# A change to a kernel

A Trainium2 kernel in raw Bass. Each change is traced through the code before it is run; then its result is given, and at the end why.

## The inputs

The reference program's inputs, by name, type and shape:

~~~text
L0_attn_x: float32 [1, 2048, 128]
L0_attn_W1: float32 [256, 128]
L0_attn_b1: float32 [256]
L0_attn_W2: float32 [128, 256]
L0_attn_b2: float32 [128]
L0_attn_Wq: float32 [128, 128]
L0_attn_Wk: float32 [128, 128]
L0_attn_Wv: float32 [128, 128]
L0_attn_Wo: float32 [128, 128]
L0_ffn_w_gate: int32 [384, 128]
L0_ffn_w_up: int32 [384, 128]
L0_ffn_w_down: int32 [128, 384]
L0_c: float32 [1, 128]
L0_wmod: float32 [128, 768]
~~~

## The kernel

This version passes the check below. Parts that the changes do not touch are left out, as marked.

~~~python
from contextlib import ExitStack
import numpy as np
import concourse.bass as bass
from concourse import mybir
F32, BF16, I32 = mybir.dt.float32, mybir.dt.bfloat16, mybir.dt.int32
ALU = mybir.AluOpType
ACT = mybir.ActivationFunctionType
AX = mybir.AxisListType
T, D, H = 2048, 128, 16
DH = D // H
P = 128
NT = T // P
BT = 512
NB = T // BT
TPB = BT // P
GH = 4
NG = H // GH
VW = 2 * DH
PARTS = 3
SHIFT_ROW = 96
HID = 384
NM = HID // P
MH = 2 * D // P
STEPS = NG * NT
EPS, LN_EPS = 1e-6, 1e-5
FFN_SCALE = 1.0 / 127.0
HEADROOM = 48.0
ARENA = 41 * 256
# ... lines 29 to 35 stand in the diff
    def __init__(self, eng, sem, start=0):
        self.eng, self.sem, self.start, self.n = eng, sem, start, 0
    def did(self, ins):
        ins.then_inc(self.sem, 1)
        self.n += 1
    def after(self):
        self.eng.wait_ge(self.sem, self.start + self.n)
def build(nc, x, columns, wmod, fixed, w1t, w2t, w_att, wgt, wut, wdt, out):
    with ExitStack() as ctx:
        def sb(name, shape, dt=F32):
            return ctx.enter_context(nc.sbuf_tensor(name, shape, dt))
        def sem(name):
            return ctx.enter_context(nc.semaphore(name))
        q_scr = nc.dram_tensor("q_scr", (PARTS, D, T), BF16, kind="Internal").ap()
        k_scr = nc.dram_tensor("k_scr", (H, PARTS, DH, T), BF16, kind="Internal").ap()
        shift_scr = nc.dram_tensor("shift_scr", (H, PARTS, T), BF16, kind="Internal").ap()
        w1_sb = sb("w1_sb", [P, MH * P])
        w2_sb = sb("w2_sb", [P, MH, D])
        w_att_sb = sb("w_att_sb", [P, 4, D])
        wk_sb, wv_sb, wq_sb, wo_sb = (w_att_sb[:, i, :] for i in range(4))
        wmod_sb = sb("wmod_sb", [P, 6 * D])
        mod = sb("mod", [P, 6 * D])
        fixed_sb = sb("fixed_sb", [P, P + H])
        ident_sb = fixed_sb[:, 0:P]
        hs_sb = fixed_sb[:, P:P + H]
        ones_bf = sb("ones_bf", [P, T], BF16)
# ... lines 62 to 67 stand in the diff
        mhalf = sb("mhalf", [P, NT])
        wg_f, wu_f = sb("wg_f", [P, HID]), sb("wu_f", [P, HID])
        wd_f = sb("wd_f", [P, NM, D])
        x_tm = sb("x_tm", [P, NT, D])
        K_op = sb("K_op", [P, H, T], BF16)
        Q_op = sb("Q_op", [P, 2 * H * BT], BF16)
        V_op = sb("V_op", [P, NT, H * VW + VW])
        probs = sb("probs", [P, 4, 2 * BT])
        O_sb = sb("O_sb", [P, NG, BT])
        arena = sb("arena", [P, ARENA])
        at = [0]
        def tmp(words, *shape, dt=F32):
            v = arena[:, at[0]:at[0] + words]
            at[0] += words
            assert at[0] <= ARENA
            if dt != F32:
                v = v.bitcast(dt)
            if len(shape) == 2:
                v = v.rearrange("p (a b) -> p a b", a=shape[0])
            return v
        num_T = tmp(BT)
        den_T = tmp(BT)
        over = at[0]
        h_tm = tmp(NT * D, NT, D)
        sp_tm = tmp(NT * D, NT, D)
# ... lines 93 to 110 stand in the diff
        at[0] = over
        rec_T = tmp(BT)
        att_T = tmp(BT)
        junk = tmp(BT)
        x1 = tmp(BT, TPB, D)
        sp1 = tmp(BT, TPB, D)
        sq1 = tmp(BT, TPB, D)
        h2 = tmp(BT, TPB, D)
        h2_T = tmp(BT)
        th = [tmp(BT) for _ in range(NM)]
        gl = [tmp(BT) for _ in range(NM)]
        hid = tmp(NM * BT, NM, BT)
        y = tmp(BT, TPB, D)
        stat = sb("stat", [P, NT, 6])
        mv = sb("mv", [P, NT, 2])
        small = sb("small", [P, 16, NT])
        (rstd, n2, a2, y0, yc, t1, t2, rt, u, ln_u, nmr, dv0, inn, dn, fac, spare) = \
            (small[:, i, :] for i in range(16))
        kmax = sb("kmax", [P, 8])
        ok = sb("ok", [P, 3, NB])
        flag_f = sb("flag_f", [P, 4])
        flag_i = sb("flag_i", [P, 2], I32)
        mx = sb("mx", [P, TPB, H])
        ps = ctx.enter_context(nc.psum_tensor("ps", [P, 8, 512], F32))
        def bank(i):
            return ps[:, i, :]
# ... lines 137 to 143 stand in the diff
        k_stored q_stored v_done kmax_ready bound shift_ready shift_stored K_filled Q_filled Q_loaded ones_ready
        scores exped pv_done o_evac norm wo_ps h2_done h2T_ps h2T_done gate_ps up_ps gate_th
# ... lines 146 to 152 stand in the diff
        o_in = [sem(f"o_in{g}") for g in range(NG)]
        K_loaded = [sem(f"K_loaded{g}") for g in range(NG)]
        def q_slot(s):
            return lambda h: Q_op[:, bass.ds(s * (H * BT) + h * BT, BT)]
        block = ctx.enter_context(nc.Block())
        QUERY_LOADS = PARTS * PARTS + 1
        @block.sync
        def _(sp):
            xt = x.rearrange("(t p) d -> p t d", p=P)
            for b in range(NB):
                sp.dma_start(x_tm[:, TPB * b:TPB * (b + 1), :], xt[:, TPB * b:TPB * (b + 1), :]).then_inc(x_in[b], 16)
            for dst, src in ((fixed_sb[:, :], fixed), (w1_sb[:, :], w1t), (w2_sb[:, :, :], w2t),
                             (w_att_sb[:, :, :], w_att)):
                sp.dma_start(dst, src).then_inc(S["w_in"], 16)
            for dst, src in ((wg_i, wgt), (wu_i, wut), (wd_i, wdt)):
                sp.dma_start(dst, src).then_inc(S["ffn_in"], 16)
# ... lines 169 to 176 stand in the diff
                    sp.dma_start(K_op[PARTS * DH * a:PARTS * DH * (a + 1), GH * g:GH * (g + 1), :], src)\
                        .then_inc(K_loaded[g], 16)
            def load_q(slot, b, loaded):
                q3 = Q_op[:, slot * H * BT:(slot + 1) * H * BT].rearrange("p (h t) -> p h t", h=H)
                tb = slice(b * BT, (b + 1) * BT)
# ... lines 182 to 210 stand in the diff
            def gather(Bk, g):
                sp.wait_ge(S["o_evac"], NG * Bk + g + 1)
                if Bk % NB and g == 0:
                    sp.wait_ge(S["norm"], Bk)
                for j in range(GH):
                    rows = slice(GH * DH * g + DH * j, GH * DH * g + DH * (j + 1))
                    sp.dma_start(num_T[rows, :], O_sb[32 * j:32 * j + DH, g, :]).then_inc(o_in[g], 16)
                    sp.dma_start(den_T[rows, :], O_sb[32 * j + DH:32 * j + 2 * DH, g, :]).then_inc(o_in[g], 16)
            ot = out.rearrange("(t p) d -> p t d", p=P)
            def store(Bk):
                b = Bk % NB
                sp.wait_ge(S["y_ready"], Bk + 1)
                sp.dma_start(ot[:, TPB * b:TPB * (b + 1), :], y).then_inc(S["y_stored"], 16)
            def blocks(p):
                for b in range(NB):
# ... lines 226 to 228 left out
                    if b + 1 < NB:
                        if not p:
                            sp.wait_ge(q_st[b + 1], 16)
                            sp.wait_ge(shift_st[b + 1], 16)
                            sp.wait_ge(S["Q_filled"], 2)
                        sp.wait_ge(S["Q_loaded"], 16 * QUERY_LOADS * (Bk + 1))
# ... lines 235 to 241 stand in the diff
                            store(Bk - 1)
                gather(NB * (p + 1) - 1, NG - 1)
                store(NB * (p + 1) - 1)
                sp.wait_ge(S["y_stored"], 16 * NB * (p + 1))
            blocks(0)
            sp.wait_ge(S["flag_ready"], 1)
            with sp.If(sp.value_load(flag_i[0:1, 0:1], min_val=0, max_val=1)):
                sp.wait_ge(S["max_zero"], 1)
                for b in range(NB):
                    sp.wait_ge(S["max_taken"], NT * GH * b + 1)
# ... lines 252 to 261 stand in the diff
            pool.memset(half[:, :], 0.5).then_inc(S["const_ready"], 1)
            pool.memset(mhalf[:, :], -0.5).then_inc(S["const_ready"], 1)
            pool.memset(V_op[:, :, :], 1.0).then_inc(S["ones_ready"], 1)
            pool.wait_ge(S["const_ready"], 2)
# ... lines 266 to 269 left out
            def fill_k(g):
                hg = slice(GH * g, GH * (g + 1))
                pool.memset(K_op[64:96, hg, :].bitcast(F32), 0.0).then_inc(S["K_filled"], 1)
                pool.wait_ge(S["K_filled"], 2 * g + 1)
                pool.memset(K_op[96:128, hg, :].bitcast(F32), ONE_PAIR).then_inc(S["K_filled"], 1)
                pool.wait_ge(S["K_filled"], 2 * g + 2)
            pool.wait_ge(S["ones_ready"], 1)
# ... lines 277 to 282 stand in the diff
                pool.wait_ge(S["q_lo"], b + 1)
                pool.dma_start(q_scr[:, :, b * BT:(b + 1) * BT].rearrange("a f t -> f a t"), q_parts[b % 2])\
                    .then_inc(q_st[b], 16)
            pool.wait_ge(S["m2_ps"], NB)
            pool.memset(Q_op[64:128, H * BT:2 * H * BT].bitcast(F32), 0.0).then_inc(S["Q_filled"], 1)
# ... lines 288 to 294 stand in the diff
                root(small[:, 3, r4], small[:, 4, r4], mhalf[:, r4], 2 * Bk + 2, "epow_in", "epow_out")
            with pool.Fori(0, NB) as b:
                tail_roots(b)
            pool.wait_ge(S["flag_ready"], 1)
            with pool.If(pool.value_load(flag_i[0:1, 0:1], min_val=0, max_val=1)):
                pool.memset(Q_op[96:128, 0:H * BT].bitcast(F32), 0.0).then_inc(S["max_zero"], 1)
# ... lines 301 to 303 left out
        def _(act):
            act.dma_start(cols[:, 0:6], columns).then_inc(S["c_in"], 16)
            act.dma_start(wmod_sb[:, :], wmod).then_inc(S["wmod_in"], 16)
            act.wait_ge(S["c_in"], 16)
            act.activation(silu_c[:, 0:1], c_c, ACT.Exp, scale=-1.0).then_inc(S["silu_ready"], 1)
            def copy_hT(b):
                act.wait_ge(S["hT_ps"], b + 1)
                act.activation(hT[:, b, :], bank(b % 2), ACT.Identity, bias=mmu_c).then_inc(S["hT_sb"], 1)
            def tanh1(b):
                for m in range(MH):
# ... lines 314 to 323 stand in the diff
            root(rt, spare, 1)
            act.wait_ge(S["stat_ready"], 1)
# ... lines 326 to 336 stand in the diff
            root(dn, inn, 4)
            act.wait_ge(S["ln_in"], 1)
            act.activation(ln_u, u, ACT.Ln).then_inc(S["ln_out"], 1)
# ... lines 340 to 385 stand in the diff
            def block_steps(Bk, tails):
                for j in range(STEPS):
                    for half_ in range(2):
                        u = 2 * j + half_
                        act.wait_ge(S["scores"], Bk * 2 * STEPS + u + 1)
                        act.activation(probs[:, 2 * (j % 2) + half_, :], slot_bank(u % 3), ACT.Exp)\
# ... lines 392 to 397 left out
            def copy_h2(Bk):
                act.wait_ge(S["h2T_ps"], Bk + 1)
                act.activation(h2_T, M_bank, ACT.Identity).then_inc(S["h2T_done"], 1)
            def gate(Bk, m, from_bank):
                act.wait_ge(S["gate_ps"], Bk * NM + m + 1)
                act.activation(th[m], from_bank, ACT.Tanh, scale=0.5).then_inc(S["gate_th"], 1)
            def blocks(p):
# ... lines 405 to 409 left out
                for m in range(NM):
                    gate(last, m, bank(m))
# ... lines 412 to 416 left out
        def _(pe):
            pe.wait_ge(S["mod_ready"], 1)
            pe.wait_ge(S["wmod_in"], 16)
            for i in range(2):
                ins = pe.matmul(bank(6 + i)[:, 0:3 * D], silu_b[:, :], wmod_sb[:, 3 * D * i:3 * D * (i + 1)],
                                start=True, stop=True)
            ins.then_inc(S["pe_mod"], 1)
            pe.wait_ge(S["w_in"], 16 * 4)
            def transposes(src, b, done):
                for t in range(TPB):
                    ins = pe.transpose(bank(b % 2)[:, P * t:P * (t + 1)], src[:, TPB * b + t, :], ident_sb)
                ins.then_inc(S[done], 1)
            def metric_T(b):
                pe.wait_ge(S["h_ready"], b + 1)
                if b >= 2:
                    pe.wait_ge(S["hT_sb"], b - 1)
                transposes(h_tm, b, "hT_ps")
# ... lines 434 to 456 stand in the diff
                if b >= 2:
                    pe.wait_ge(S["vT_sb"], b - 1)
                transposes(sp_tm, b, "vT_ps")
            def k_of(b):
# ... lines 461 to 474 stand in the diff
                ins.then_inc(S["v_ps"], 1)
            def nk(b):
# ... lines 477 to 517 stand in the diff
                g, kt = divmod(j, NT)
                if kt == 0 and start:
                    pe.wait_ge(K_loaded[g], 16 * PARTS)
                queries = q_slot(Bk % 2)
                for half_ in range(2):
# ... lines 523 to 527 left out
                    for i in range(2):
                        h = GH * g + 2 * half_ + i
                        ins = pe.matmul(slot_bank(u % 3)[:, i, :], K_op[:, h, P * kt:P * (kt + 1)], queries(h),
                                        start=True, stop=True)
                    ins.then_inc(S["scores"], 1)
            def product(Bk, j):
# ... lines 534 to 537 left out
                for i in range(GH):
                    h = GH * g + i
                    ins = pe.matmul(O_bank[32 * i:32 * (i + 1), :], V_op[:, kt, VW * h:VW * h + 32],
                                    probs[:, 2 * (j % 2) + i // 2, BT * (i % 2):BT * (i % 2 + 1)],
                                    start=kt == 0, stop=kt == NT - 1, tile_position=(0, 32 * i))
                if kt == NT - 1:
                    ins.then_inc(S["pv_done"], 1)
            def t_wo(Bk):
                pe.wait_ge(S["norm"], Bk + 1)
                for t in range(TPB):
                    ins = pe.matmul(M_bank[:, P * t:P * (t + 1)], att_T[:, P * t:P * (t + 1)], wo_sb,
                                    start=True, stop=True)
                ins.then_inc(S["wo_ps"], 1)
            def t_transpose(Bk):
                pe.wait_ge(S["h2_done"], Bk + 1)
                for t in range(TPB):
                    ins = pe.transpose(M_bank[:, P * t:P * (t + 1)], h2[:, t, :], ident_sb)
                ins.then_inc(S["h2T_ps"], 1)
# ... lines 556 to 564 left out
            def t_down(Bk, to):
                pe.wait_ge(S["glu_done"], Bk * NM + NM)
                for t in range(TPB):
                    for m in range(NM):
                        ins = pe.matmul(to[:, P * t:P * (t + 1)], hid[:, m, P * t:P * (t + 1)], wd_f[:, m, :],
                                        start=m == 0, stop=m == NM - 1)
                ins.then_inc(S["down_ps"], 1)
# ... lines 572 to 587 left out
                        if j == AT_DOWN:
                            t_down(Bk - 1, M_bank)
            def blocks(p):
# ... lines 591 to 596 stand in the diff
                product(last, STEPS - 1)
                t_wo(last)
                t_transpose(last)
                for m in range(NM):
                    t_gate(last, m, bank(m))
                    t_up(last, m, bank(3 + m))
                if p == 0:
                    pe.wait_ge(S["flag_in"], 1)
                    pe.matmul(M_bank[0:1, 0:1], flag_f[:, 0:1], flag_f[:, 1:2], start=True, stop=True)\
                        .then_inc(S["flag_ps"], 1)
# ... lines 607 to 613 stand in the diff
                q_all = q_slot(0)
                with pe.Fori(0, NB) as b:
                    pe.wait_ge(S["max_loaded"], 16 * PARTS * PARTS * (b + 1))
                    for h in range(H):
                        for t in range(TPB):
                            pe.wait_ge(S["max_taken"], b * (H * TPB) + h * TPB + t + 1)
                            for i in range(NB):
                                ins = pe.matmul(bank(i), q_all(h)[:, P * t:P * (t + 1)],
                                                K_op[:, h, BT * i:BT * (i + 1)], start=True, stop=True)
                            ins.then_inc(S["max_scores"], 1)
                    pe.wait_ge(S["max_taken"], (b + 1) * (H * TPB) + 1)
                    for t in range(TPB):
                        ins = pe.transpose(M_bank[0:H, P * t:P * (t + 1)], mx[:, t, :], ident_sb)
                    ins.then_inc(S["max_T"], 1)
                blocks(1)
        @block.vector
        def _(dve):
# ... lines 631 to 633 left out
            def split_shift(c, sf, parts):
                c.after()
                c.did(dve.tensor_copy(parts[:, 0, :], sf))
                c.after()
                c.did(dve.tensor_tensor(sf, sf, parts[:, 0, :], ALU.subtract))
                c.after()
                c.did(dve.tensor_copy(parts[:, 1, :], sf))
                c.after()
                dve.tensor_tensor(parts[:, 2, :], sf, parts[:, 1, :], ALU.subtract).then_inc(S["shift_ready"], 1)
            def newton(dst, rough, a, tmp_):
                vec.did(dve.reciprocal(tmp_, rough))
                vec.after()
                vec.did(dve.scalar_tensor_tensor(tmp_, a, 0.5, tmp_, ALU.mult, ALU.mult))
                vec.after()
                vec.did(dve.scalar_tensor_tensor(dst, rough, 0.5, tmp_, ALU.mult, ALU.add))
# ... lines 649 to 652 left out
            for b in range(NB):
# ... lines 654 to 656 left out
                if b == 1:
                    dve.wait_ge(S["silu_ready"], 1)
# ... lines 659 to 662 left out
                    dve.tensor_scalar(silu_b[:, :], ones_bf[:, 0:P], silu_c[:, 0:1], c_c, ALU.mult, ALU.mult)\
                        .then_inc(S["mod_ready"], 1)
# ... lines 665 to 668 left out
            dve.tensor_scalar(spare, mv[:, :, 1], LN_EPS, None, ALU.add).then_inc(S["root_in"], 1)
            dve.wait_ge(S["pe_mod"], 1)
# ... lines 671 to 679 left out
            dve.scalar_tensor_tensor(nmr, mv[:, :, 0], -1.0, rstd, ALU.mult, ALU.mult).then_inc(S["stat_ready"], 1)
# ... lines 681 to 690 left out
            for b in range(NB):
# ... lines 692 to 695 left out
                dve.tensor_tensor(hb, hb, row3(0, TPB), ALU.add).then_inc(S["h_ready"], 1)
# ... lines 697 to 704 left out
            dve.tensor_scalar(a2, n2, 1.0, EPS, ALU.add, ALU.add).then_inc(S["root_in"], 1)
# ... lines 706 to 711 left out
            dve.scalar_tensor_tensor(t2, yc, 1.0, t1, ALU.add, ALU.mult).then_inc(S["root_in"], 1)
            vec.did(dve.tensor_tensor(dv0, y0, yc, ALU.subtract))
            vec.after()
            dve.wait_ge(S["root_in"], 3)
            vec.did(dve.tensor_tensor(t1, dv0, dv0, ALU.mult))
            vec.after()
            vec.did(dve.tensor_tensor(t1, n2, t1, ALU.subtract))
# ... lines 719 to 723 left out
            dve.tensor_tensor(u, yc, rt, ALU.add).then_inc(S["ln_in"], 1)
            dve.wait_ge(S["root_out"], 4)
            newton(dn, dn, inn, t1)
            vec.did(dve.tensor_scalar(t1, dn, EPS, None, ALU.add))
# ... lines 728 to 731 left out
            vec.did(dve.scalar_tensor_tensor(fac, ln_u, 0.001, fac, ALU.max, ALU.mult))
            vec.after()
            vec.did(dve.tensor_tensor(sp_tm[:, :, 0], dv0, fac, ALU.mult))
            for b in range(NB):
                for t in range(TPB * b, TPB * (b + 1)):
                    ins = dve.tensor_scalar(sp_tm[:, t, 1:D], sp_tm[:, t, 1:D], fac[:, t:t + 1], None, ALU.mult)
                    if t % TPB < TPB - 1:
                        vec.did(ins)
                ins.then_inc(S["v_ready"], 1)
            def metric(b):
                dve.wait_ge(S["m2_sb"], b + 1)
                vec.did(dve.tensor_scalar(g_fm[:, b, :], g_fm[:, b, :], 0.1, eta_c, ALU.mult, ALU.add))
                vec.after()
                vec.did(dve.scalar_tensor_tensor(g_fm[:, b, :], g_fm[:, b, :], -1.0, g_fm[:, b, :],
                                                 ALU.mult, ALU.max))
# ... lines 747 to 818 stand in the diff
                    dve.wait_ge(o_in[g], 16 * 2 * GH * Bk)
                dve.tensor_copy(O_sb[:, g, :], O_bank).then_inc(S["o_evac"], 1)
            TAIL_STEPS = 29
            class Tail:
# ... lines 823 to 825 left out
                def normalise(self):
# ... lines 827 to 829 left out
                    c.did(dve.reciprocal(rec_T, den_T))
                    c.did(dve.tensor_scalar(junk, den_T, SUM_FLOOR, None, ALU.is_ge, ALU.min, accum_out=ok[:, 1, 0:1]))
                    c.after()
                    dve.tensor_tensor(att_T, num_T, rec_T, ALU.mult).then_inc(S["norm"], 1)
                    c.did(dve.tensor_scalar(junk, num_T, BIG, None, ALU.is_le, ALU.min, accum_out=ok[:, 1, 1:2]))
                    c.after()
                    c.did(dve.tensor_scalar(junk, num_T, -BIG, None, ALU.is_ge, ALU.min, accum_out=ok[:, 1, 2:3]))
                    c.after()
                    c.did(dve.tensor_tensor(ok[:, 0, 0:3], ok[:, 0, 0:3], ok[:, 1, 0:3], ALU.min))
                def residual(self):
# ... lines 840 to 844 left out
                    c.did(dve.tensor_scalar(flat, M_bank, 0.1, 8.0, ALU.mult, ALU.min))
# ... lines 846 to 848 left out
                    for t in range(TPB):
                        c.did(dve.tensor_tensor_reduce(sq1[:, t, 1:D], sp1[:, t, 1:D], sp1[:, t, 1:D], 1.0, 0.0,
                                                       ALU.mult, ALU.add, var[:, t:t + 1]))
                    c.after()
                    dve.tensor_scalar(arg, var, 1.0, EPS, ALU.add, ALU.add).then_inc(S["epow_in"], 1)
# ... lines 854 to 867 left out
                    dve.tensor_scalar(var, mv[:, r4, 1], LN_EPS, None, ALU.add).then_inc(S["epow_in"], 1)
# ... lines 869 to 875 left out
                    dve.tensor_tensor(h2, h2, row3(3, TPB), ALU.add).then_inc(S["h2_done"], 1)
                def gated(self, m, gates):
                    n = self.Bk * NM + m
                    dve.wait_ge(S["gate_th"], n + 1)
                    dve.scalar_tensor_tensor(gl[m], th[m], 1.0, gates, ALU.add, ALU.mult).then_inc(S["gated"], 1)
                def glu(self, m, ups):
# ... lines 882 to 884 left out
                    dve.tensor_tensor(hid[:, m, :], ups, gl[m], ALU.mult).then_inc(S["glu_done"], 1)
                def result(self, downs):
# ... lines 887 to 892 left out
                    dve.tensor_tensor(y, y, x1, ALU.add).then_inc(S["y_ready"], 1)
                    assert c.n == TAIL_STEPS, c.n
            def blocks(p):
                for g in range(NG - 1):
                    evacuate(NB * p, g)
                if p == 0:
                    for b in range(NB):
                        dve.wait_ge(q_st[b], 16)
                        dve.wait_ge(shift_st[b], 16)
# ... lines 902 to 917 left out
                if p == 0:
                    tail.c.after()
                    dve.tensor_reduce(flag_f[:, 0:1], ok[:, 0, 0:3], AX.X, ALU.min).then_inc(S["flag_in"], 1)
                tail.residual()
                for m in range(NM):
                    tail.gated(m, bank(m))
                    tail.glu(m, bank(3 + m))
# ... lines 925 to 928 left out
                tail.result(bank(6))
# ... lines 930 to 932 left out
            with dve.If(dve.value_load(flag_i[0:1, 0:1], min_val=0, max_val=1)):
                MAX_STEPS = 4
                with dve.Fori(0, NB) as b:
                    for h in range(H):
                        for t in range(TPB):
                            dve.wait_ge(S["max_scores"], b * (H * TPB) + h * TPB + t + 1)
                            dve.tensor_reduce(mx[:, t, h:h + 1], ps[:, 0:NB, :], AX.XY, ALU.max)\
                                .then_inc(S["max_taken"], 1)
# ... lines 941 to 947 stand in the diff
_NAMES = ["x", "columns", "wmod", "fixed", "w1t", "w2t", "w_att", "wgt", "wut", "wdt"]
def kernel(**inputs):
    import concourse.bacc as _bacc
# ... lines 951 to 956 left out
    heads = np.repeat(np.eye(H, dtype=np.float32), DH, axis=0)
    lay = {
        "x": a["L0_attn_x"][0],
        "columns": np.concatenate([a["L0_attn_b1"].reshape(MH, P).T, a["L0_attn_b2"].reshape(D, 1), eta, -mu,
# ... lines 961 to 964 left out
        "w2t": a["L0_attn_W2"].T.reshape(MH, P, D).transpose(1, 0, 2),
# ... lines 966 to 979 left out
~~~

## The check

Each version is built for the chip and then run in the instruction-level simulator with its race detector on. The run must end, and the outputs must be finite and agree with the reference within bounds. A version can fail by a data race, a semaphore race, a deadlock, NaN or inf, wrong values, a read of memory that it has not written, or a refusal by the build. The simulator fills memory that was never written with NaN and refuses most reads of bytes that still belong to an earlier tile.

## Change 1, to the kernel above

~~~diff
--- before.py
+++ after.py
@@ -29,7 +29,7 @@
 SUM_FLOOR = 2.0 ** -86
 BIG = 1.0e38
 AT_WO, AT_TR, AT_GATE, AT_UP, AT_DOWN = 7, 14, (18, 22, 27), (20, 25, 30), 37
-NQ_BANK = (7, 0, 1, 4)
+M1_BANK, M2_BANK, NQ_BANK = ((2, 3), (4, 5), (6, 7), (7, 6)), (6, 7, 6, 7), (2, 3, 4, 5)
 AT_Q = (4, 12, 20)
 ONE_PAIR = float(np.array([0x3F803F80], np.uint32).view(np.float32)[0])
 class Chain:
@@ -62,6 +62,7 @@
         cols = sb("cols", [P, 8])
         b1_c, b2_c, eta_c, mmu_c, c_c, eta_s = cols[:, 0:2], cols[:, 2:3], cols[:, 3:4], cols[:, 4:5], cols[:, 5:6], \
             cols[:, 6:7]
+        hs_bf = sb("hs_bf", [P, H], BF16)
         silu_c = sb("silu_c", [P, 2])
         silu_b = sb("silu_b", [P, P])
         half = sb("half", [P, NT])
@@ -93,18 +94,20 @@
         g_fm = tmp(NB * BT, NB, BT)
         q_parts = [tmp(PARTS * BT // 2, PARTS, BT, dt=BF16) for _ in range(2)]
         shift_f = [O_sb[0:H, b, :] for b in range(NB)]
-        shift_parts = [tmp(PARTS * BT // 2, PARTS, BT, dt=BF16)[0:H, :, :] for _ in range(2)]
+        shift_bf = tmp(NB * BT // 2, NB, BT, dt=BF16)[0:H, :, :]
+        shift_parts = shift_bf[:, 0:PARTS, :]
         vT = h_tm.rearrange("p (b a) d -> p b (a d)", b=NB)
         spare_sp = sp_tm.rearrange("p (b a) d -> p b (a d)", b=NB)
-        qf, rq = spare_sp[:, 0, :], spare_sp[:, 1, :]
-        sqqs = [num_T, den_T]
+        qfs = [spare_sp[:, 0, :], spare_sp[:, 1, :]]
+        rqs = [spare_sp[:, 2, :], spare_sp[:, 3, :]]
+        sqqs = [v[:, BT // 2 * i:BT // 2 * (i + 1)].bitcast(BF16) for v in (num_T, den_T) for i in range(2)]
         second = Q_op[:, H * BT:2 * H * BT].bitcast(F32)
         hT = second[:, 0:NB * BT].rearrange("p (a b) -> p a b", a=NB)
         m1s = second[:, NB * BT:NB * BT + 2 * MH * BT].rearrange("p (a m b) -> p a m b", a=2, m=MH)
         k_parts = [probs[:, i, 0:PARTS * BT // 2].bitcast(BF16).rearrange("p (a b) -> p a b", a=PARTS)
-                   for i in range(2)]
+                   for i in range(2)] + [tmp(PARTS * BT // 2, PARTS, BT, dt=BF16)]
         rks = [probs[:, 2, 0:BT], probs[:, 2, BT:2 * BT]]
-        sqks = [probs[:, 3, 0:BT], probs[:, 3, BT:2 * BT]]
+        sqks = [probs[:, 3, BT // 2 * b:BT // 2 * (b + 1)].bitcast(BF16) for b in range(NB)]
         junk2 = probs[:, 3, BT:2 * BT]
         wg_i, wu_i = wg_f[:, :].bitcast(I32), wu_f[:, :].bitcast(I32)
         wd_i = wd_f[:, :, :].rearrange("p a b -> p (a b)").bitcast(I32)
@@ -137,7 +140,7 @@
         def slot_bank(s):
             return ps[:, 2 * s:2 * s + 2, :]
         O_bank, M_bank = bank(6), bank(7)
-        names = """c_in wmod_in w_in ffn_in const_ready pe_mod mod_ready silu_ready ffn_ready
+        names = """c_in wmod_in w_in hs_ready ffn_in const_ready pe_mod mod_ready silu_ready ffn_ready
         vec root_in root_out stat_ready xn_done ln_in ln_out h_ready v_ready
         hT_ps hT_sb m1_ps m1_sb m2_ps m2_sb vT_ps vT_sb k_ps q_ps v_ps
         k_hi k_res k_mid k_lo q_f q_hi q_res q_mid q_lo k_sq q_sq nk_ps nk_done nq_ps
@@ -146,7 +149,7 @@
         gated glu_done down_ps y_ready y_stored tail epow_in epow_out flag_in flag_ps flag_ready
         max_loaded shift_saved max_zero max_scores max_taken max_T""".split()
         S = {n: sem(n) for n in names}
-        k_st = [[sem(f"k_st{i}{n}") for n in range(PARTS)] for i in range(2)]
+        k_st = [[sem(f"k_st{i}{n}") for n in range(PARTS)] for i in range(3)]
         q_st = [sem(f"q_st{b}") for b in range(NB)]
         shift_st = [sem(f"shift_st{b}") for b in range(NB)]
         x_in = [sem(f"x_in{b}") for b in range(NB)]
@@ -169,8 +172,8 @@
             def store_k(b):
                 for n, part in enumerate(("k_hi", "k_mid", "k_lo")):
                     sp.wait_ge(S[part], b + 1)
-                    sp.dma_start(k_scr[:, n, :, b * BT:(b + 1) * BT], k_parts[b % 2][:, n, :])\
-                        .then_inc(k_st[b % 2][n], 16)
+                    sp.dma_start(k_scr[:, n, :, b * BT:(b + 1) * BT], k_parts[b % 3][:, n, :])\
+                        .then_inc(k_st[b % 3][n], 16)
             def load_k(g):
                 src = k_scr[GH * g:GH * (g + 1), :, :, :].rearrange("h a i t -> (a i) h t")
                 for a in range(PARTS):
@@ -182,29 +185,27 @@
                 for s in range(PARTS * PARTS):
                     src = q_scr[s // PARTS, :, tb].rearrange("(h i) t -> i h t", i=DH)
                     sp.dma_start(q3[DH * s:DH * (s + 1), :, :], src).then_inc(loaded, 16)
-            def load_shift(slot, b, loaded):
+            def load_shift(slot, b, loaded, parts):
                 q3 = Q_op[:, slot * H * BT:(slot + 1) * H * BT].rearrange("p (h t) -> p h t", h=H)
                 tb = slice(b * BT, (b + 1) * BT)
-                sp.dma_start(q3[SHIFT_ROW:SHIFT_ROW + PARTS, :, :],
-                             shift_scr[:, :, tb].rearrange("h a t -> a h t")).then_inc(loaded, 16)
-            store_k(0)
+                sp.dma_start(q3[SHIFT_ROW:SHIFT_ROW + parts, :, :],
+                             shift_scr[:, 0:parts, tb].rearrange("h a t -> a h t")).then_inc(loaded, 16)
+            for b in range(NB):
+                store_k(b)
+            sp.wait_ge(S["K_filled"], 2)
+            for i in range(3):
+                for n in range(PARTS):
+                    sp.wait_ge(k_st[i][n], 16 * len(range(i, NB, 3)))
+            load_k(0)
             sp.wait_ge(S["q_lo"], 1)
             sp.dma_start(q_scr[:, :, 0:BT].rearrange("a f t -> f a t"), q_parts[0]).then_inc(q_st[0], 16)
-            store_k(1)
             sp.wait_ge(q_st[0], 16)
             sp.wait_ge(S["Q_filled"], 1)
             load_q(0, 0, S["Q_loaded"])
-            for b in range(2, NB):
-                store_k(b)
-            for i in range(2):
-                for n in range(PARTS):
-                    sp.wait_ge(k_st[i][n], 16 * NB // 2)
-            sp.wait_ge(S["K_filled"], 2)
-            load_k(0)
             sp.wait_ge(S["shift_ready"], 1)
-            sp.dma_start(shift_scr[:, :, 0:BT], shift_parts[0]).then_inc(shift_st[0], 16)
+            sp.dma_start(shift_scr[:, 0, 0:BT], shift_bf[:, 0, :]).then_inc(shift_st[0], 16)
             sp.wait_ge(shift_st[0], 16)
-            load_shift(0, 0, S["Q_loaded"])
+            load_shift(0, 0, S["Q_loaded"], 1)
             for g in range(1, NG):
                 sp.wait_ge(S["K_filled"], 2 * (g + 1))
                 load_k(g)
@@ -235,7 +236,7 @@
                         if Bk:
                             sp.wait_ge(S["scores"], 2 * STEPS * Bk)
                         load_q((b + 1) % 2, b + 1, S["Q_loaded"])
-                        load_shift((b + 1) % 2, b + 1, S["Q_loaded"])
+                        load_shift((b + 1) % 2, b + 1, S["Q_loaded"], PARTS if p else 1)
                     for g in range(NG - 1):
                         gather(Bk, g)
                         if b and g == 1:
@@ -252,10 +253,10 @@
                     load_q(0, b, S["max_loaded"])
                     sp.wait_ge(S["max_loaded"], 16 * PARTS * PARTS * (b + 1))
                     sp.wait_ge(S["shift_ready"], NB + b + 1)
-                    sp.dma_start(shift_scr[:, :, b * BT:(b + 1) * BT], shift_parts[0]).then_inc(S["shift_saved"], 16)
+                    sp.dma_start(shift_scr[:, :, b * BT:(b + 1) * BT], shift_parts).then_inc(S["shift_saved"], 16)
                     sp.wait_ge(S["shift_saved"], 16 * (b + 1))
                 load_q(0, 0, S["Q_loaded"])
-                load_shift(0, 0, S["Q_loaded"])
+                load_shift(0, 0, S["Q_loaded"], PARTS)
                 blocks(1)
         @block.gpsimd
         def _(pool):
@@ -277,6 +278,9 @@
             fill_k(0)
             pool.memset(Q_op[64:128, 0:H * BT].bitcast(F32), 0.0).then_inc(S["Q_filled"], 1)
             pool.wait_ge(S["Q_filled"], 1)
+            pool.wait_ge(S["w_in"], 16 * 4)
+            pool.tensor_copy(hs_bf[:, :], hs_sb).then_inc(S["hs_ready"], 1)
+            pool.wait_ge(S["hs_ready"], 1)
             for g in range(1, NG):
                 fill_k(g)
             for b in range(1, NB):
@@ -288,7 +292,7 @@
             pool.wait_ge(S["Q_filled"], 2)
             for b in range(1, NB):
                 pool.wait_ge(S["shift_ready"], b + 1)
-                pool.dma_start(shift_scr[:, :, b * BT:(b + 1) * BT], shift_parts[b % 2]).then_inc(shift_st[b], 16)
+                pool.dma_start(shift_scr[:, 0, b * BT:(b + 1) * BT], shift_bf[:, b, :]).then_inc(shift_st[b], 16)
             def tail_roots(Bk):
                 r4 = slice(0, TPB)
                 root(small[:, 1, r4], small[:, 2, r4], half[:, r4], 2 * Bk + 1, "epow_in", "epow_out")
@@ -314,10 +318,10 @@
                     act.wait_ge(S["m1_ps"], MH * b + m + 1)
                     if b >= 2:
                         act.wait_ge(S["m2_ps"], b - 1)
-                    act.activation(m1s[:, b % 2, m, :], bank(2 + m), ACT.Tanh, bias=b1_c[:, m:m + 1]).then_inc(S["m1_sb"], 1)
+                    act.activation(m1s[:, b % 2, m, :], bank(M1_BANK[b][m]), ACT.Tanh, bias=b1_c[:, m:m + 1]).then_inc(S["m1_sb"], 1)
             def tanh2(b):
                 act.wait_ge(S["m2_ps"], b + 1)
-                act.activation(g_fm[:, b, :], bank(4 + b % 2), ACT.Tanh, bias=b2_c).then_inc(S["m2_sb"], 1)
+                act.activation(g_fm[:, b, :], bank(M2_BANK[b]), ACT.Tanh, bias=b2_c).then_inc(S["m2_sb"], 1)
             def root(dst, src, n):
                 act.wait_ge(S["root_in"], n)
                 act.activation(dst, src, ACT.Sqrt).then_inc(S["root_out"], 1)
@@ -326,11 +330,7 @@
             for t in range(NT):
                 act.activation(h_tm[:, t, :], x_tm[:, t, :], ACT.Identity, scale=rstd[:, t:t + 1],
                                bias=nmr[:, t:t + 1]).then_inc(S["xn_done"], 1)
-            copy_hT(0)
-            copy_hT(1)
-            tanh1(0)
-            tanh2(0)
-            for b in range(2, NB):
+            for b in range(NB):
                 copy_hT(b)
             root(y0, a2, 2)
             root(rt, t2, 3)
@@ -340,46 +340,56 @@
             def copy_vT(b):
                 act.wait_ge(S["vT_ps"], b + 1)
                 act.activation(vT[:, b, :], bank(b % 2), ACT.Identity).then_inc(S["vT_sb"], 1)
-            def k_split(b):
-                i = b % 2
+            def k_split1(b):
                 act.wait_ge(S["k_ps"], b + 1)
-                if b >= 2:
+                if b == 3:
                     for n in range(PARTS):
-                        act.wait_ge(k_st[i][n], 16)
-                    act.wait_ge(S["nk_ps"], b - 1)
-                act.activation(k_parts[i][:, 0, :], bank(2 + i), ACT.Identity).then_inc(S["k_hi"], 1)
-                act.activation(sqks[i], bank(2 + i), ACT.Square).then_inc(S["k_sq"], 1)
+                        act.wait_ge(k_st[0][n], 16)
+                act.activation(k_parts[b % 3][:, 0, :], bank(2 + b % 2), ACT.Identity).then_inc(S["k_hi"], 1)
+                act.activation(sqks[b], bank(2 + b % 2), ACT.Square).then_inc(S["k_sq"], 1)
+            def k_split2(b):
                 act.wait_ge(S["k_res"], b + 1)
-                act.activation(k_parts[i][:, 1, :], rks[i], ACT.Identity).then_inc(S["k_mid"], 1)
-            def q_split(b):
+                act.activation(k_parts[b % 3][:, 1, :], rks[b % 2], ACT.Identity).then_inc(S["k_mid"], 1)
+            def q_split1(b):
                 act.wait_ge(S["q_f"], b + 1)
                 if b >= 2:
                     act.wait_ge(q_st[b - 2], 16)
-                    act.wait_ge(S["nq_ps"], b - 1)
-                act.activation(q_parts[b % 2][:, 0, :], qf, ACT.Identity).then_inc(S["q_hi"], 1)
-                act.activation(sqqs[b % 2], qf, ACT.Square).then_inc(S["q_sq"], 1)
+                act.activation(q_parts[b % 2][:, 0, :], qfs[b % 2], ACT.Identity).then_inc(S["q_hi"], 1)
+                act.activation(sqqs[b], qfs[b % 2], ACT.Square).then_inc(S["q_sq"], 1)
+            def q_split2(b):
                 act.wait_ge(S["q_res"], b + 1)
-                act.activation(q_parts[b % 2][:, 1, :], rq, ACT.Identity).then_inc(S["q_mid"], 1)
+                act.activation(q_parts[b % 2][:, 1, :], rqs[b % 2], ACT.Identity).then_inc(S["q_mid"], 1)
             def bound(b):
                 act.wait_ge(S["nq_ps"], b + 1)
                 act.wait_ge(S["kmax_ready"], 1)
                 act.activation(shift_f[b], bank(NQ_BANK[b])[0:H, :], ACT.Sqrt, scale=kmax[0:H, NB:NB + 1])\
                     .then_inc(S["bound"], 1)
+            tanh1(0)
+            tanh1(1)
+            tanh2(0)
             copy_vT(0)
-            for b in range(NB):
-                if b + 1 < NB:
-                    copy_vT(b + 1)
-                k_split(b)
-                if b == 0:
-                    q_split(0)
-            tanh1(1)
             tanh2(1)
+            copy_vT(1)
+            k_split1(0)
+            copy_vT(2)
+            k_split2(0)
+            k_split1(1)
+            tanh1(2)
+            k_split2(1)
+            copy_vT(3)
+            k_split1(2)
+            tanh2(2)
+            k_split2(2)
+            k_split1(3)
+            tanh1(3)
+            k_split2(3)
+            q_split1(0)
+            tanh2(3)
+            q_split2(0)
             bound(0)
-            for b in range(2, NB):
-                tanh1(b)
-                tanh2(b)
-                q_split(b - 1)
-            q_split(NB - 1)
+            for b in range(1, NB):
+                q_split1(b)
+                q_split2(b)
             for b in range(1, NB):
                 bound(b)
             act.wait_ge(S["q_lo"], NB)
@@ -434,23 +444,22 @@
             def metric(b):
                 pe.wait_ge(S["hT_sb"], b + 1)
                 for m in range(MH):
-                    if b:
-                        pe.wait_ge(S["m1_sb"], MH * (b - 1) + m + 1)
-                    pe.matmul(bank(2 + m), w1_sb[:, P * m:P * (m + 1)], hT[:, b, :], start=True, stop=True)\
+                    if b == 2:
+                        pe.wait_ge(S["m2_sb"], m + 1)
+                    if b == 3:
+                        pe.wait_ge(*((S["m1_sb"], MH * b) if m == 0 else (S["m2_sb"], b)))
+                    pe.matmul(bank(M1_BANK[b][m]), w1_sb[:, P * m:P * (m + 1)], hT[:, b, :], start=True, stop=True)\
                         .then_inc(S["m1_ps"], 1)
             def metric2(b):
                 pe.wait_ge(S["m1_sb"], MH * (b + 1))
-                if b >= 2:
-                    pe.wait_ge(S["m2_sb"], b - 1)
                 for m in range(MH):
-                    ins = pe.matmul(bank(4 + b % 2), w2_sb[:, m, :], m1s[:, b % 2, m, :], start=m == 0, stop=m == MH - 1)
+                    ins = pe.matmul(bank(M2_BANK[b]), w2_sb[:, m, :], m1s[:, b % 2, m, :],
+                                    start=m == 0, stop=m == MH - 1)
                 ins.then_inc(S["m2_ps"], 1)
-            metric_T(0)
-            metric_T(1)
+            for b in range(NB):
+                metric_T(b)
             metric(0)
-            metric2(0)
-            for b in range(2, NB):
-                metric_T(b)
+            metric(1)
             def v_T(b):
                 pe.wait_ge(S["v_ready"], b + 1)
                 pe.wait_ge(S["hT_sb"], NB)
@@ -461,14 +470,10 @@
                 pe.wait_ge(S["vT_sb"], b + 1)
                 if b >= 2:
                     pe.wait_ge(S["k_res"], b - 1)
-                else:
-                    pe.wait_ge(S["m1_sb"], MH)
                 pe.matmul(bank(2 + b % 2), wk_sb, vT[:, b, :], start=True, stop=True).then_inc(S["k_ps"], 1)
             def v_of(b):
                 if b >= 2:
                     pe.wait_ge(S["v_done"], b - 1)
-                else:
-                    pe.wait_ge(S["m2_sb"], 1)
                 for t in range(TPB):
                     ins = pe.matmul(bank(4 + b % 2)[:, P * t:P * (t + 1)], vT[:, b, P * t:P * (t + 1)], wv_sb,
                                     start=True, stop=True)
@@ -477,41 +482,43 @@
                 pe.wait_ge(S["k_sq"], b + 1)
                 if b:
                     pe.wait_ge(S["nk_done"], b)
-                pe.matmul(bank(6)[0:H, :], hs_sb, sqks[b % 2], start=True, stop=True).then_inc(S["nk_ps"], 1)
+                pe.matmul(bank(0)[0:H, :], hs_bf[:, :], sqks[b], start=True, stop=True).then_inc(S["nk_ps"], 1)
             def q_of(b):
-                if b == 1:
-                    pe.wait_ge(S["nk_done"], NB)
-                if b >= 2:
+                if b:
                     pe.wait_ge(S["q_f"], b)
-                pe.matmul(bank(6 if b else 7), wq_sb, vT[:, b, :], start=True, stop=True).then_inc(S["q_ps"], 1)
+                pe.matmul(bank(1), wq_sb, vT[:, b, :], start=True, stop=True).then_inc(S["q_ps"], 1)
             def nq(b):
                 pe.wait_ge(S["q_sq"], b + 1)
-                if NQ_BANK[b] == 4:
-                    pe.wait_ge(S["m2_sb"], NB)
-                pe.matmul(bank(NQ_BANK[b])[0:H, :], hs_sb, sqqs[b % 2], start=True, stop=True).then_inc(S["nq_ps"], 1)
+                pe.matmul(bank(NQ_BANK[b])[0:H, :], hs_bf[:, :], sqqs[b], start=True, stop=True).then_inc(S["nq_ps"], 1)
+            metric2(0)
             v_T(0)
-            for b in range(NB):
-                if b + 1 < NB:
-                    v_T(b + 1)
-                k_of(b)
-                v_of(b)
-                if b == 0:
-                    q_of(0)
-                else:
-                    nk(b - 1)
-                if b == 1:
-                    nq(0)
-            nk(NB - 1)
+            metric2(1)
+            v_T(1)
+            k_of(0)
+            v_of(0)
+            k_of(1)
+            v_of(1)
+            v_T(2)
+            metric(2)
+            v_T(3)
+            k_of(2)
+            v_of(2)
+            metric2(2)
+            k_of(3)
+            v_of(3)
             pe.wait_ge(S["vT_sb"], NB)
+            pe.wait_ge(S["hs_ready"], 1)
+            nk(0)
+            q_of(0)
+            metric(3)
+            for b in range(1, NB):
+                nk(b)
             pe.wait_ge(S["k_res"], NB)
             pe.wait_ge(S["v_done"], NB)
+            nq(0)
+            metric2(3)
             for b in range(1, NB):
-                metric(b)
-                metric2(b)
-                if b >= 2:
-                    q_of(b - 1)
-            q_of(NB - 1)
-            for b in range(1, NB):
+                q_of(b)
                 nq(b)
             def score(Bk, j):
                 start = isinstance(Bk, int) and Bk == 0
@@ -591,6 +598,8 @@
                 first, last = NB * p, NB * (p + 1) - 1
                 pe.wait_ge(S["Q_loaded"], 16 * QUERY_LOADS * (first + 1))
                 block_steps(first, False)
+                if p == 0:
+                    pe.wait_ge(S["ffn_ready"], 3)
                 with pe.Fori(first + 1, last + 1) as Bk:
                     pe.wait_ge(S["Q_loaded"], 16 * QUERY_LOADS * (Bk + 1))
                     block_steps(Bk, True)
@@ -607,7 +616,6 @@
                 t_down(last, bank(6))
             for done in ("vT_sb", "k_res", "v_done", "nk_done", "q_f", "bound"):
                 pe.wait_ge(S[done], NB)
-            pe.wait_ge(S["ffn_ready"], 3)
             blocks(0)
             pe.wait_ge(S["flag_ready"], 1)
             with pe.If(pe.value_load(flag_i[0:1, 0:1], min_val=0, max_val=1)):
@@ -747,72 +755,85 @@
                 vec.after()
             def queries(b):
                 dve.wait_ge(S["q_ps"], b + 1)
-                if b:
-                    dve.wait_ge(S["q_sq"], b)
-                    dve.wait_ge(S["q_res"], b)
-                dve.scalar_tensor_tensor(qf, bank(6 if b else 7), eta_s, g_fm[:, b, :], ALU.mult, ALU.mult)\
+                if b >= 2:
+                    dve.wait_ge(S["q_sq"], b - 1)
+                    dve.wait_ge(S["q_res"], b - 1)
+                dve.scalar_tensor_tensor(qfs[b % 2], bank(1), eta_s, g_fm[:, b, :], ALU.mult, ALU.mult)\
                     .then_inc(S["q_f"], 1)
+            def queries_rest(b):
                 dve.wait_ge(S["q_hi"], b + 1)
-                if b:
-                    dve.wait_ge(S["q_mid"], b)
+                if b >= 2:
+                    dve.wait_ge(S["q_mid"], b - 1)
+                    dve.wait_ge(S["q_lo"], b - 1)
                 dve.wait_ge(S["q_f"], b + 1)
-                dve.tensor_tensor(rq, qf, q_parts[b % 2][:, 0, :], ALU.subtract).then_inc(S["q_res"], 1)
+                dve.tensor_tensor(rqs[b % 2], qfs[b % 2], q_parts[b % 2][:, 0, :], ALU.subtract)\
+                    .then_inc(S["q_res"], 1)
             def queries_low(b):
                 dve.wait_ge(S["q_mid"], b + 1)
-                dve.tensor_tensor(q_parts[b % 2][:, 2, :], rq, q_parts[b % 2][:, 1, :], ALU.subtract)\
+                dve.wait_ge(S["q_res"], b + 1)
+                dve.tensor_tensor(q_parts[b % 2][:, 2, :], rqs[b % 2], q_parts[b % 2][:, 1, :], ALU.subtract)\
                     .then_inc(S["q_lo"], 1)
             def k_max(b):
                 dve.wait_ge(S["nk_ps"], b + 1)
-                dve.tensor_reduce(kmax[0:H, b:b + 1], bank(6)[0:H, :], AX.X, ALU.max).then_inc(S["nk_done"], 1)
+                dve.tensor_reduce(kmax[0:H, b:b + 1], bank(0)[0:H, :], AX.X, ALU.max).then_inc(S["nk_done"], 1)
             def shift(b):
                 dve.wait_ge(S["bound"], b + 1)
-                vec.did(dve.tensor_scalar(shift_f[b], shift_f[b], -1.0 - 1e-5, HEADROOM, ALU.mult, ALU.add))
-                if b >= 2:
-                    dve.wait_ge(shift_st[b - 2], 16)
-                split_shift(vec, shift_f[b], shift_parts[b % 2])
+                dve.tensor_scalar(shift_bf[:, b, :], shift_f[b], -1.0 - 2.0 ** -7, HEADROOM, ALU.mult, ALU.add)\
+                    .then_inc(S["shift_ready"], 1)
             vec.did(dve.tensor_scalar(eta_s, eta_c, DH ** -0.5, None, ALU.mult))
-            metric(0)
-            dve.wait_ge(S["ones_ready"], 1)
-            for b in range(NB):
-                i = b % 2
+            def k_rest(b):
                 dve.wait_ge(S["k_sq"], b + 1)
                 if b >= 2:
                     dve.wait_ge(S["k_mid"], b - 1)
                     dve.wait_ge(S["k_lo"], b - 1)
-                dve.tensor_tensor(rks[i], bank(2 + i), k_parts[i][:, 0, :], ALU.subtract).then_inc(S["k_res"], 1)
+                dve.tensor_tensor(rks[b % 2], bank(2 + b % 2), k_parts[b % 3][:, 0, :], ALU.subtract)\
+                    .then_inc(S["k_res"], 1)
+            def k_low(b):
+                dve.wait_ge(S["k_mid"], b + 1)
+                dve.wait_ge(S["k_res"], b + 1)
+                dve.tensor_tensor(k_parts[b % 3][:, 2, :], rks[b % 2], k_parts[b % 3][:, 1, :], ALU.subtract)\
+                    .then_inc(S["k_lo"], 1)
+            def values(b):
                 dve.wait_ge(S["v_ps"], b + 1)
                 for t in range(TPB):
                     ins = dve.tensor_copy(
                         V_op[:, TPB * b + t, 0:H * VW].rearrange("p (h w) -> p h w", h=H)[:, :, 0:DH],
-                        bank(4 + i)[:, P * t:P * (t + 1)].rearrange("p (h i) -> p h i", h=H))
+                        bank(4 + b % 2)[:, P * t:P * (t + 1)].rearrange("p (h i) -> p h i", h=H))
                     if t < TPB - 1:
                         vec.did(ins)
                 ins.then_inc(S["v_done"], 1)
-                dve.wait_ge(S["k_mid"], b + 1)
-                dve.wait_ge(S["k_res"], b + 1)
-                dve.tensor_tensor(k_parts[i][:, 2, :], rks[i], k_parts[i][:, 1, :], ALU.subtract)\
-                    .then_inc(S["k_lo"], 1)
-                if b == 0:
-                    queries(0)
-                    queries_low(0)
-                else:
-                    k_max(b - 1)
-            k_max(NB - 1)
+            dve.wait_ge(S["ones_ready"], 1)
+            for b in range(NB):
+                k_rest(b)
+                values(b)
+                k_low(b)
+                if b < 3:
+                    metric(b)
+            k_max(0)
+            queries(0)
+            queries_rest(0)
+            k_max(1)
+            queries_low(0)
+            for b in range(2, NB):
+                k_max(b)
             dve.wait_ge(S["nk_done"], NB)
             dve.tensor_reduce(kmax[0:H, NB:NB + 1], kmax[0:H, 0:NB], AX.X, ALU.max).then_inc(S["kmax_ready"], 1)
+            queries(1)
+            queries_rest(1)
+            shift(0)
+            metric(3)
+            queries_low(1)
+            for b in range(2, NB):
+                queries(b)
+                queries_rest(b)
+                queries_low(b)
+            for b in range(1, NB):
+                shift(b)
             dve.wait_ge(S["ffn_in"], 16 * 3)
-            vec.after()
-            shift(0)
-            for b in range(1, NB):
-                metric(b)
-                queries(b)
-                queries_low(b)
             dve.tensor_scalar(wg_f[:, :], wg_i, FFN_SCALE, None, ALU.mult).then_inc(S["ffn_ready"], 1)
             dve.tensor_scalar(wu_f[:, :], wu_i, FFN_SCALE, None, ALU.mult).then_inc(S["ffn_ready"], 1)
             dve.tensor_scalar(wd_f[:, :, :].rearrange("p a b -> p (a b)"), wd_i, FFN_SCALE, 0.5, ALU.mult, ALU.mult)\
                 .then_inc(S["ffn_ready"], 1)
-            for b in range(1, NB):
-                shift(b)
             def evacuate(Bk, g):
                 dve.wait_ge(S["pv_done"], Bk * NG + g + 1)
                 if not (isinstance(Bk, int) and Bk == 0):
@@ -941,7 +962,7 @@
                     c = Chain(dve, S["vec"], b * MAX_STEPS + vec.n)
                     dve.wait_ge(S["max_T"], b + 1)
                     c.did(dve.tensor_scalar(shift_f[0], M_bank[0:H, :], -1.0, None, ALU.mult))
-                    split_shift(c, shift_f[0], shift_parts[0])
+                    split_shift(c, shift_f[0], shift_parts)
                     assert c.n == MAX_STEPS
                     dve.wait_ge(S["shift_saved"], 16 * (b + 1))
                 blocks(1)
~~~

### Trace

1. Hunks in order.
   - Constants: `M1_BANK`, `M2_BANK` and a new `NQ_BANK` move the metric and norm matmuls among banks 2 to 7.
   - SBUF: new `hs_bf` [P,16] bf16.
   - Arena: `shift_bf`, two `qfs`/`rqs`, four bf16 `sqqs`, a third `k_parts`, four bf16 `sqks`.
   - Semaphores: `hs_ready` is new, and `k_st` has three rows.
   - SP: `store_k` uses `b % 3`, the startup is reordered, and `load_shift` takes a row count.
   - Pool: copies `hs_sb` to `hs_bf`; shift stores carry one row.
   - ACT: the hT copies come first, `k_split`/`q_split` are cut in two, and a hand-written interleave with the tanh calls follows.
   - PE: new `metric` waits, `nk` in bank 0, `q_of` in bank 1, a hand-written order, and the `ffn_ready` wait moved.
   - DVE: functions are split and reordered, and the pass-0 shift is one bf16 row.

2. Space. In arena words, `over` is 1024. The three 2048-word tiles reach 7168, `q_parts` 8704, `shift_bf` 9728 and the third `k_parts` 10496. `ARENA` = 41*256 = 10496, so the `<=` assert holds.
   SBUF bytes per partition: K_op 65536, Q_op 32768, V_op 17408, probs 16384, O_sb 8192, arena 41984 and x_tm 8192 make 190464. The FFN weights add 4608, w1/w2/w_att 4096, wmod and mod 6144, fixed 576, ones 4096, giving 209984. The rest is stat 384, mv 128, small 1024, kmax 32, ok 48, flags 24, mx 256, cols 32, hs_bf 32, silu_c 8, silu_b 512 and the halves 128: 2608.
   The total is 212592. The Trainium skill's SBUF page gives about 208 KiB usable, which is 212992. Rounding the few odd sizes up to 32 bytes adds about 80, and it still fits.

3. New operands. `pool.tensor_copy(hs_bf[:, :], hs_sb)` is SBUF to SBUF after `w_in` reaches 64. `nk` has bf16 `hs_bf` and bf16 `sqks`, and PE waits `hs_ready` first. The rows `shift_bf[:, b, :]` are written by DVE before `shift_ready` rises. With one row loaded, the other fixed rows of the Q slot hold the Pool memset's zeros (`Q_op[64:128, ...]`). These close.

4. Do the early bank reuses hold? Bank 2 holds m1(0,0); `metric2(0)` waits `m1_sb` 2 before `k_of(0)` writes bank 2. Bank 4 holds m1(1,0); `metric2(1)` waits `m1_sb` 4 before `v_of(0)`. `metric(2)` writes banks 6 and 7 after `m2_sb` 1 and 2. `metric2(2)` rewrites bank 6 after `m1_sb` 6. `metric(3)` writes bank 7 after `m1_sb` 6 and bank 6 after `m2_sb` 3. Bank 0 for `nk(0)` follows `vT_sb` 4. All closed by printed waits.

5. Now the three hand-written orders, for liveness. Through the first trips:
   - ACT: `tanh1(0)`, `tanh1(1)`, `tanh2(0)`, `copy_vT(0)`, `tanh2(1)` and `copy_vT(1)` are met by PE's `metric(0)`, `metric(1)`, `metric2(0)`, `v_T(0)`, `metric2(1)`, `v_T(1)`.
   - `copy_vT(2)` needs `vT_ps` 3. PE reaches `v_T(2)` after `k_of(1)` and `v_of(1)`, which need `vT_sb` 2. Met.
   - `k_split2(0)` needs `k_res` 1, from DVE `k_rest(0)` after `k_sq` 1. Met.
   - `tanh1(2)` needs `m1_ps` 6; `metric(2)` needs only `m2_sb` 2. Met.
   - DVE's loop reaches `metric(2)` with `m2_sb` 3, which `tanh2(2)` gives after `metric2(2)`. Met.
   - `k_split1(3)` waits `k_st[0][n]` 16, from SP's `store_k(0)`, which needs only block 0's parts. Met.

6. The middle. ACT runs `tanh1(3)` once PE has passed `nk(0)`, `q_of(0)` and `metric(3)`; those need `k_sq` 1, `hs_ready`, `m1_sb` 6 and `m2_sb` 3, all available. `k_split2(3)` then gives `k_mid` 4, and DVE finishes `k_low(3)`. DVE does `k_max(0)` (`nk_done` = 1) and `queries(0)` (`q_f` = 1). ACT's `q_split1(0)` gives `q_hi` = 1 and `q_sq` = 1, so DVE does `queries_rest(0)` (`q_res` = 1).

7. The end of that interleave. Can ACT pass `tanh2(3)`?
   - ACT: `act.wait_ge(S["m2_ps"], b + 1)` with b = 3 asks for `m2_ps` 4. Its next call is `q_split2(0)`, the first to raise `q_mid`.
   - PE: the fourth `m2_ps` comes from `metric2(3)`, after `for b in range(1, NB): nk(b)`. In `nk`, `pe.wait_ge(S["nk_done"], b)` asks 1, 2 and 3 in turn.
   - DVE: `k_max(0)` and `k_max(1)` give `nk_done` = 2. Between `k_max(1)` and `for b in range(2, NB): k_max(b)` stands `queries_low(0)`, whose first line is `dve.wait_ge(S["q_mid"], b + 1)`, asking `q_mid` 1.

   PE passes `nk(1)` and `nk(2)`, so `nk_ps` reaches 3, and then stops at `nk(3)` with `nk_done` = 2 against 3. DVE stops at `q_mid` = 0 against 1. ACT stops at `m2_ps` = 3 against 4.

8. Does any other line break the ring? `q_mid` is raised only in `q_split2`, `nk_done` only in `k_max`, and `m2_ps` only in `metric2`; the first calls beyond each stop are behind it on the same stream. All three call sequences are printed whole. The overview page says each engine has its own instruction stream and program counter, and these waits sit in program order within each. Pool and SP raise none of the three. The ring ACT to PE to DVE to ACT therefore closes on every schedule.

9. Remaining places. SP has stored all of K by then and waits for `q_lo` 1, which comes from the same stuck `queries_low(0)`. Pool stops in its query stores at `q_lo`. Later changes, such as the `NQ_BANK` reuse of banks 2 to 5 and the moved `ffn_ready` wait, lie beyond the stop. `bound(0)` and `shift(0)` are not reached either.

10. Weighing. Space and operand rules close, and the bank reuses before the stop are ordered by printed waits. The one fault found is certain: `tanh2(3)` waits on `metric2(3)`, held behind `nk(3)`, which needs `k_max(2)`, held behind `queries_low(0)`, which needs `q_split2(0)`, placed after `tanh2(3)`. The forecast is a hang in the setup phase, before any score is computed.

Verdict before the run: it deadlocks (chance of passing: 3 in 100).

### Result

The version deadlocked.

~~~text
DeadlockException: Deadlock detected!
simulate(): machine quiescent with 9 timeline(s) still parked — deadlock:
  Core 0: DVE waits for ACT, ACT waits for PE, PE waits for DVE.
  The program has branches, so an instruction said to be still to come may never run.
  Core 0: DVE is stuck at I-7098 (EventSemaphore, just before kernel.py:774): q_mid (Sem137) is 0 and must be >= 1. ACT I-800 (Activation, kernel.py:361) would add 1, but comes 1 instruction after I-798, where ACT is stuck; 3 more instructions would add to it.
  Core 0: ACT is stuck at I-798 (Activation, kernel.py:324): m2_ps (Sem123) is 3 and must be >= 4. PE I-2582 (Matmult, kernel.py:456) would add 1, but comes 4 instructions after I-2575, where PE is stuck.
  Core 0: PE is stuck at I-2575 (Matmult, kernel.py:485): nk_done (Sem142) is 2 and must be >= 3. DVE I-7101 (TensorReduce, kernel.py:778) would add 1, but comes 2 instructions after I-7098, where DVE is stuck; 1 more instruction would add to it.
  Core 0: PL is stuck at I-630 (DMACopy, kernel.py:288): q_lo (Sem138) is 0 and must be >= 2. DVE I-7099 (TensorTensor, kernel.py:774) would add 1, but comes 1 instruction after I-7098, where DVE is stuck; 3 more instructions would add to it.
  Core 0: SP is stuck at I-101 (DMACopy, kernel.py:201): q_lo (Sem138) is 0 and must be >= 1. DVE I-7099 (TensorTensor, kernel.py:774) would add 1, but comes 1
~~~

## Why change 1 failed

Another version passed the same check. Against the failing version:

~~~diff
--- before.py
+++ after.py
@@ -384,8 +384,8 @@
             tanh1(3)
             k_split2(3)
             q_split1(0)
+            q_split2(0)
             tanh2(3)
-            q_split2(0)
             bound(0)
             for b in range(1, NB):
                 q_split1(b)
@@ -811,11 +811,11 @@
                     metric(b)
             k_max(0)
             queries(0)
+            k_max(1)
             queries_rest(0)
-            k_max(1)
+            k_max(2)
+            k_max(3)
             queries_low(0)
-            for b in range(2, NB):
-                k_max(b)
             dve.wait_ge(S["nk_done"], NB)
             dve.tensor_reduce(kmax[0:H, NB:NB + 1], kmax[0:H, 0:NB], AX.X, ALU.max).then_inc(S["kmax_ready"], 1)
             queries(1)
~~~

The three engines wait in a ring.

- **ACT** stands at `tanh2(3)`, whose `act.wait_ge(S["m2_ps"], b + 1)` asks for 4 and has 3. `q_split2(0)`, the first call to raise `q_mid`, comes next in its stream.
- **PE** would raise `m2_ps` to 4 in `metric2(3)`, but that follows the loop of `nk(b)`. `nk(3)` asks `nk_done` for 3 and finds the 2 from `k_max(0)` and `k_max(1)`.
- **DVE** would supply the third in `k_max(2)`, but `queries_low(0)` stands in front of it and waits for `q_mid` 1, which is 0.

SP and Pool, parked on `q_lo`, are victims.

The repair cuts the ring in two places. ACT runs `q_split2(0)` before `tanh2(3)`; its `q_res` 1 comes from `queries_rest(0)`, ahead of the stop. DVE runs `k_max(2)` and `k_max(3)` before `queries_low(0)`. By the printed waits either cut alone would open this ring (not run). They cure it, and no wait is removed.

The deciding rule can be read from the message, which puts each missing increment after the instruction where its engine is stuck: a wait blocks everything behind it in its engine's stream. The Trainium skill's overview says each engine has its own instruction stream and synchronizes only through semaphores, and its hang page lists unsatisfiable waits as a cause, so a chip would hang too.

The trace in hindsight. The forecast was right, and by the true cause. Step 7 decided it: it set the three streams side by side and reached the message's values, `m2_ps` 3 against 4, `nk_done` 2 against 3 and `q_mid` 0 against 1. Step 8 closed it by showing that each needed increment lies behind a stop.

Step 5 has one false statement: "`metric(2)` needs only `m2_sb` 2". It also waits for `hT_sb` 3, which the earlier `copy_hT` calls supply, so nothing changes. Step 1 also lists the four `sqks` under the arena, though they are views of `probs`; step 2 counts no arena words for them, so its sum stands. The space total of step 2 recounts to 212592. The run reached the simulator, so the build accepted the kernel's space and operands; bank reuse past the stop is not settled by it.

To carry over. When calls on several engines are re-interleaved by hand, write each engine's new call order beside the others and, at each wait, check that the call raising its semaphore is not queued behind a wait that depends on this one.
